# Table-lookup pipeline spread over both tiles of a pair, with a staging buffer for looked-up rows and two small buffers folded into existing ones

A Trainium2 kernel in raw Bass, reviewed for correctness before it was run.

## The reference

~~~python
import numpy as np
import jax
import jax.numpy as jnp
def _softmax(x, axis=-1):
    return jax.nn.softmax(x, axis=axis)
def _gelu(x):
    return jax.nn.gelu(x, approximate=True)
def _silu(x):
    return jax.nn.silu(x)
def _sigmoid(x):
    return jax.nn.sigmoid(x)
def _layernorm(x, axis=-1, eps=1e-05):
    m = jnp.mean(x, axis=axis, keepdims=True)
    v = jnp.var(x, axis=axis, keepdims=True)
    return (x - m) / jnp.sqrt(v + eps)
def _scatter_add(tgt, idx, src, axis=0):
    return tgt.at[idx].add(src)
def _segment_sum(src, seg, n):
    return jax.ops.segment_sum(src, seg, n)
kernel_name = 'mk_dlrm_tower_d1_rec_r8_e22437'
def setup_inputs(seed: int=0):
    np.random.seed(seed)
    _w = jnp.asarray
    def _rec_inputs():
        import jax
        import jax.numpy as jnp
        _tk = jax.random.key(seed)
        ids = jnp.stack([jax.random.randint(jax.random.fold_in(_tk, 200 + f), (2048,), 0, v, jnp.int32) for f, v in enumerate([12500, 12500, 1250, 125000, 12500, 12500, 1250, 12500, 1000, 1000, 1000, 1000, 12500, 1250, 12500, 1000, 1000, 1000, 1000, 1000, 12500, 12500, 1250, 1000, 1000, 1000])], axis=1)
        tbl_0 = 0.05 * jax.random.normal(jax.random.fold_in(_tk, 500 + 0), (12500, 128), jnp.float32)
        tbl_1 = 0.05 * jax.random.normal(jax.random.fold_in(_tk, 500 + 1), (12500, 128), jnp.float32)
        tbl_2 = 0.05 * jax.random.normal(jax.random.fold_in(_tk, 500 + 2), (1250, 128), jnp.float32)
        tbl_3 = 0.05 * jax.random.normal(jax.random.fold_in(_tk, 500 + 3), (125000, 128), jnp.float32)
        tbl_4 = 0.05 * jax.random.normal(jax.random.fold_in(_tk, 500 + 4), (12500, 128), jnp.float32)
        tbl_5 = 0.05 * jax.random.normal(jax.random.fold_in(_tk, 500 + 5), (12500, 128), jnp.float32)
        tbl_6 = 0.05 * jax.random.normal(jax.random.fold_in(_tk, 500 + 6), (1250, 128), jnp.float32)
        tbl_7 = 0.05 * jax.random.normal(jax.random.fold_in(_tk, 500 + 7), (12500, 128), jnp.float32)
        tbl_8 = 0.05 * jax.random.normal(jax.random.fold_in(_tk, 500 + 8), (1000, 128), jnp.float32)
        tbl_9 = 0.05 * jax.random.normal(jax.random.fold_in(_tk, 500 + 9), (1000, 128), jnp.float32)
        tbl_10 = 0.05 * jax.random.normal(jax.random.fold_in(_tk, 500 + 10), (1000, 128), jnp.float32)
        tbl_11 = 0.05 * jax.random.normal(jax.random.fold_in(_tk, 500 + 11), (1000, 128), jnp.float32)
        tbl_12 = 0.05 * jax.random.normal(jax.random.fold_in(_tk, 500 + 12), (12500, 128), jnp.float32)
        tbl_13 = 0.05 * jax.random.normal(jax.random.fold_in(_tk, 500 + 13), (1250, 128), jnp.float32)
        tbl_14 = 0.05 * jax.random.normal(jax.random.fold_in(_tk, 500 + 14), (12500, 128), jnp.float32)
        tbl_15 = 0.05 * jax.random.normal(jax.random.fold_in(_tk, 500 + 15), (1000, 128), jnp.float32)
        tbl_16 = 0.05 * jax.random.normal(jax.random.fold_in(_tk, 500 + 16), (1000, 128), jnp.float32)
        tbl_17 = 0.05 * jax.random.normal(jax.random.fold_in(_tk, 500 + 17), (1000, 128), jnp.float32)
        tbl_18 = 0.05 * jax.random.normal(jax.random.fold_in(_tk, 500 + 18), (1000, 128), jnp.float32)
        tbl_19 = 0.05 * jax.random.normal(jax.random.fold_in(_tk, 500 + 19), (1000, 128), jnp.float32)
        tbl_20 = 0.05 * jax.random.normal(jax.random.fold_in(_tk, 500 + 20), (12500, 128), jnp.float32)
        tbl_21 = 0.05 * jax.random.normal(jax.random.fold_in(_tk, 500 + 21), (12500, 128), jnp.float32)
        tbl_22 = 0.05 * jax.random.normal(jax.random.fold_in(_tk, 500 + 22), (1250, 128), jnp.float32)
        tbl_23 = 0.05 * jax.random.normal(jax.random.fold_in(_tk, 500 + 23), (1000, 128), jnp.float32)
        tbl_24 = 0.05 * jax.random.normal(jax.random.fold_in(_tk, 500 + 24), (1000, 128), jnp.float32)
        tbl_25 = 0.05 * jax.random.normal(jax.random.fold_in(_tk, 500 + 25), (1000, 128), jnp.float32)
        _rk = jax.random.fold_in(_tk, 7)
        r_dense_features = -0.000520686 + 1.00062 * jax.random.normal(jax.random.fold_in(_rk, 101), (2048, 128), jnp.float32)
        W_top1 = 0.0405887 * jax.random.normal(jax.random.fold_in(_tk, 801), (607, 512), jnp.float32)
        W_top2 = 0.0441942 * jax.random.normal(jax.random.fold_in(_tk, 802), (512, 256), jnp.float32)
        W_top3 = 0.0625 * jax.random.normal(jax.random.fold_in(_tk, 803), (256, 1), jnp.float32)
        b_top1 = jnp.zeros((512,), jnp.float32)
        b_top2 = jnp.zeros((256,), jnp.float32)
        return (r_dense_features, ids, tbl_0, tbl_1, tbl_2, tbl_3, tbl_4, tbl_5, tbl_6, tbl_7, tbl_8, tbl_9, tbl_10, tbl_11, tbl_12, tbl_13, tbl_14, tbl_15, tbl_16, tbl_17, tbl_18, tbl_19, tbl_20, tbl_21, tbl_22, tbl_23, tbl_24, tbl_25, W_top1, b_top1, W_top2, b_top2, W_top3)
    r_dense_features, ids, tbl_0, tbl_1, tbl_2, tbl_3, tbl_4, tbl_5, tbl_6, tbl_7, tbl_8, tbl_9, tbl_10, tbl_11, tbl_12, tbl_13, tbl_14, tbl_15, tbl_16, tbl_17, tbl_18, tbl_19, tbl_20, tbl_21, tbl_22, tbl_23, tbl_24, tbl_25, W_top1, b_top1, W_top2, b_top2, W_top3 = _rec_inputs()
    def _L0_rec_setup():
        import jax, jax.numpy as jnp
        import numpy as np
        F = 26
        N = F + 1
        _TRIU_I, _TRIU_J = np.triu_indices(N, k=1)
        key = jax.random.key(seed)
        k1, k2 = jax.random.split(key)
        B, D = (2048, 128)
        dense_features = jax.random.normal(k1, (B, D), dtype=jnp.float32)
        sparse_features = jax.random.normal(k2, (B, F, D), dtype=jnp.float32)
        return {'dense_features': dense_features, 'sparse_features': sparse_features}
    _L0_rec_all = _L0_rec_setup()
    _L0_rec_in = {k: v for k, v in _L0_rec_all.items() if k in ()}
    del _L0_rec_all
    return {'r_dense_features': r_dense_features, 'ids': ids, 'tbl_0': tbl_0, 'tbl_1': tbl_1, 'tbl_2': tbl_2, 'tbl_3': tbl_3, 'tbl_4': tbl_4, 'tbl_5': tbl_5, 'tbl_6': tbl_6, 'tbl_7': tbl_7, 'tbl_8': tbl_8, 'tbl_9': tbl_9, 'tbl_10': tbl_10, 'tbl_11': tbl_11, 'tbl_12': tbl_12, 'tbl_13': tbl_13, 'tbl_14': tbl_14, 'tbl_15': tbl_15, 'tbl_16': tbl_16, 'tbl_17': tbl_17, 'tbl_18': tbl_18, 'tbl_19': tbl_19, 'tbl_20': tbl_20, 'tbl_21': tbl_21, 'tbl_22': tbl_22, 'tbl_23': tbl_23, 'tbl_24': tbl_24, 'tbl_25': tbl_25, 'W_top1': W_top1, 'b_top1': b_top1, 'W_top2': W_top2, 'b_top2': b_top2, 'W_top3': W_top3}
def reference(r_dense_features, ids, tbl_0, tbl_1, tbl_2, tbl_3, tbl_4, tbl_5, tbl_6, tbl_7, tbl_8, tbl_9, tbl_10, tbl_11, tbl_12, tbl_13, tbl_14, tbl_15, tbl_16, tbl_17, tbl_18, tbl_19, tbl_20, tbl_21, tbl_22, tbl_23, tbl_24, tbl_25, W_top1, b_top1, W_top2, b_top2, W_top3):
    import jax
    import jax.numpy as jnp
    def _L0_rec_ref(dense_features, sparse_features):
        import jax, jax.numpy as jnp
        import numpy as np
        F = 26
        N = F + 1
        _TRIU_I, _TRIU_J = np.triu_indices(N, k=1)
        combined = jnp.concatenate([dense_features[:, None, :], sparse_features], axis=1)
        interactions = jnp.einsum('bnd,bmd->bnm', combined, combined)
        interactions_flat = interactions[:, _TRIU_I, _TRIU_J]
        return jnp.concatenate([dense_features, interactions_flat], axis=1)
    e = jnp.stack([tbl_0[ids[:, 0]], tbl_1[ids[:, 1]], tbl_2[ids[:, 2]], tbl_3[ids[:, 3]], tbl_4[ids[:, 4]], tbl_5[ids[:, 5]], tbl_6[ids[:, 6]], tbl_7[ids[:, 7]], tbl_8[ids[:, 8]], tbl_9[ids[:, 9]], tbl_10[ids[:, 10]], tbl_11[ids[:, 11]], tbl_12[ids[:, 12]], tbl_13[ids[:, 13]], tbl_14[ids[:, 14]], tbl_15[ids[:, 15]], tbl_16[ids[:, 16]], tbl_17[ids[:, 17]], tbl_18[ids[:, 18]], tbl_19[ids[:, 19]], tbl_20[ids[:, 20]], tbl_21[ids[:, 21]], tbl_22[ids[:, 22]], tbl_23[ids[:, 23]], tbl_24[ids[:, 24]], tbl_25[ids[:, 25]]], axis=1)
    z = _L0_rec_ref(r_dense_features, e)
    z = z.reshape(z.shape[0], -1)
    h = jnp.concatenate([z, r_dense_features], axis=1)
    h = jnp.maximum(h @ W_top1 + b_top1, 0.0)
    h = jnp.maximum(h @ W_top2 + b_top2, 0.0)
    y = h @ W_top3
    return y
_drawn_inputs = setup_inputs
def setup_inputs(seed=0):
    import zlib
    import numpy as np
    out = dict(_drawn_inputs(seed))
    spreads = {'b_top1': (0.0, 0.1), 'b_top2': (0.0, 0.1)}
    factors = {}
    for name, (base, spread) in spreads.items():
        noise = np.random.default_rng([zlib.crc32(name.encode()), seed]).standard_normal(out[name].shape)
        drawn = base * np.exp(spread * noise) if base else spread * noise
        out[name] = jnp.asarray(drawn.astype(out[name].dtype))
    for name, factor in factors.items():
        out[name] = (out[name] * factor).astype(out[name].dtype)
    return out
~~~

## The kernel before

This version passed the check below.

~~~python
import numpy as np
import concourse.bass as bass
from concourse import mybir
from contextlib import ExitStack
P = 128
D = 128
TABLES = 26
FEATURES = TABLES + 1
SLOT = 28
LOOKED = [8, 9, 10, 11, 15, 16, 17, 18]
GATHERED = [k for k in range(TABLES) if k not in LOOKED]
LOOKS = len(LOOKED)
PARTS = 8
GROUP_OF = 4
GROUPS = -(-len(GATHERED) // GROUP_OF)
STEPS = 2
IN_QUADRANT = P // STEPS // 4
SHIFTS = (FEATURES - 1) // 2
CHUNK_I = 9
CHUNKS = FEATURES // CHUNK_I
CHUNK_ROWS = CHUNK_I * SHIFTS
BANK = 512
H1 = 512
H2 = 256
L1 = H1 // P
L2 = H2 // P
def tables_of(group):
    return GATHERED[group * GROUP_OF:(group + 1) * GROUP_OF]
def runs_of(group):
    runs = []
    for n, k in enumerate(tables_of(group)):
        if runs and runs[-1][1] + runs[-1][2] == k:
            runs[-1][2] += 1
        else:
            runs.append([n, k, 1])
    return runs
def looks_after(group):
    return [r for r in range(LOOKS) if 1 + r * (GROUPS - 1) // LOOKS == group]
def splits_after(group):
    return [n for n in range(LOOKS) if n * (GROUPS - 1) // LOOKS == group]
def build(nc, dense_t, ids, ids_t, tables, w1_dense, w1_pairs, b1, w2, b2, w3, y):
    fp32, fp32r, int32 = mybir.dt.float32, mybir.dt.float32r, mybir.dt.int32
    ALU = mybir.AluOpType
    ACT = mybir.ActivationFunctionType
    batch = ids.shape[0]
    tiles = batch // P
    assert batch % (2 * P) == 0 and tiles >= 6
    look_rows = tables[LOOKED[0]].shape[0] // PARTS
    assert all(tables[k].shape[0] == look_rows * PARTS for k in LOOKED)
    assert look_rows <= P and look_rows * PARTS <= 4096 and 2 <= LOOKS <= 8
    ctx = ExitStack()
    with ctx:
        def sbuf(name, shape, dt=fp32):
            return ctx.enter_context(nc.sbuf_tensor(name, shape, dt))
        def psum(name, shape):
            return ctx.enter_context(nc.psum_tensor(name, shape, fp32))
        def sem(name):
            return ctx.enter_context(nc.semaphore(name))
        rows = [sbuf(f"rows{u}", [P, len(GATHERED), D]) for u in range(2)]
        index = [sbuf(f"index{u}", [P, TABLES], int32) for u in range(2)]
        turned = sbuf("turned", [D, 2, P, SLOT])
        grams = [sbuf(f"grams{u}", [P, FEATURES, P]) for u in range(2)]
        pairs = [sbuf(f"pairs{u}", [P, CHUNKS, P]) for u in range(2)]
        hidden1 = sbuf("hidden1", [P, L1, P])
        hidden2 = sbuf("hidden2", [P, L2, P])
        y_row = sbuf("y_row", [LOOKS, batch])
        dense_sb = sbuf("dense_sb", [D, batch])
        identity = sbuf("identity", [P, P])
        look_ids_int = y_row[:].bitcast(int32)
        look_ids = sbuf("look_ids", [P, batch], fp32r)
        spreader = sbuf("spreader", [P, LOOKS, P], fp32r)
        row_number_int = sbuf("row_number_int", [P, PARTS], int32)
        row_number = sbuf("row_number", [P, PARTS])
        table_high = sbuf("table_high", [P, LOOKS, PARTS, D], fp32r)
        table_low = sbuf("table_low", [P, LOOKS, PARTS, D], fp32r)
        match = [sbuf(f"match{b}", [P, PARTS, 2 * P], fp32r) for b in range(2)]
        w1_dense_two = sbuf("w1_dense_two", [D, 2, H1])
        w1_dense_sum = w1_dense_two[:, 0, :]
        w1_pairs_sb = sbuf("w1_pairs_sb", [CHUNK_ROWS, CHUNKS, H1])
        w2_sb = sbuf("w2_sb", [P, L1, H2])
        w3_sb = sbuf("w3_sb", [P, L2])
        b1_sb = sbuf("b1_sb", [P, L1])
        b2_sb = sbuf("b2_sb", [P, L2])
        scratch = [nc.dram_tensor(f"scratch{u}", (FEATURES, FEATURES + SHIFTS, P), fp32).ap() for u in range(2)]
        def raw_table(n):
            place = turned[0:look_rows, 1] if n < 2 else grams[(n - 2) // 3][0:look_rows]
            at = (n if n < 2 else (n - 2) % 3) * PARTS * D
            return place.rearrange("p a b -> p (a b)")[:, at:at + PARTS * D]
        turn_ps = [psum(f"turn_ps{b}", [P, BANK]) for b in range(2)]
        gram_ps = [psum(f"gram_ps{b}", [P, BANK]) for b in range(2)]
        layer1_ps = psum("layer1_ps", [P, L1, P])
        layer23_ps = psum("layer23_ps", [P, BANK // P, P])
        layer2_ps = layer23_ps[:, 0:L2, :]
        layer3_ps = layer23_ps[0:1, L2, :]
        spread_ps = psum("spread_ps", [P, BANK])
        look_ps = psum("look_ps", [P, BANK])
        index_in = [sem(f"index_in{u}") for u in range(2)]
        look_ids_in = sem("look_ids_in")
        raw_table_in = [sem(f"raw_table_in{n}") for n in range(LOOKS)]
        dense_in = sem("dense_in")
        weights_in = sem("weights_in")
        gathered = [[sem(f"gathered{u}_{g}") for g in range(GROUPS)] for u in range(2)]
        tiles_opened = sem("tiles_opened")
        zeroed = sem("zeroed")
        identity_made = sem("identity_made")
        look_constants_made = sem("look_constants_made")
        look_constants_ready = sem("look_constants_ready")
        look_ids_zero = sem("look_ids_zero")
        look_ids_ready = sem("look_ids_ready")
        tables_high = sem("tables_high")
        tables_split = sem("tables_split")
        weights_summed = sem("weights_summed")
        turn_done = [sem(f"turn_done{u}") for u in range(2)]
        turned_dve = sem("turned_dve")
        turned_act = sem("turned_act")
        spread_done = sem("spread_done")
        match_ready = sem("match_ready")
        look_done = sem("look_done")
        looked = sem("looked")
        gram_done = sem("gram_done")
        grams_dve = sem("grams_dve")
        grams_act = sem("grams_act")
        scratch_in = [sem(f"scratch_in{u}") for u in range(2)]
        pairs_in = [sem(f"pairs_in{u}") for u in range(2)]
        layer1_done = sem("layer1_done")
        hidden1_ready = sem("hidden1_ready")
        layer2_done = sem("layer2_done")
        hidden2_ready = sem("hidden2_ready")
        layer3_done = sem("layer3_done")
        y_copied = sem("y_copied")
        y_stored = sem("y_stored")
        WRITES, READS = 2 * 16, CHUNKS * 16
        def after(eng, sem, count):
            if not isinstance(count, int) or count > 0:
                eng.wait_ge(sem, count)
        def bank_of(u, group):
            return (GROUPS * u + group) % 2
        def groups_in_bank(bank, m, u, group):
            return GROUPS * m + (GROUPS * u + group + 1 - bank) // 2
        block = ctx.enter_context(nc.Block())
        @block.sync
        def _(sp):
            def known(value):
                return value if isinstance(value, int) else sp.snap(sp.to_reg(value))
            def load_index(m, u):
                first = known((2 * m + u) * P)
                after(sp, turn_done[u], known(GROUPS * m))
                sp.dma_start(index[u][:], ids[bass.ds(first, P), :]).then_inc(index_in[u], 16)
            def repack(m, u):
                t = 2 * m + u
                copied, reads, writes, layer1s = (
                    known(v) for v in (STEPS * (t + 1), READS * m, WRITES * (m + 1), t - 1))
                sp.wait_ge(grams_dve, copied)
                sp.wait_ge(grams_act, copied)
                after(sp, pairs_in[u], reads)
                sp.dma_start(scratch[u][:, 0:FEATURES, :], grams[u][0:FEATURES]).then_inc(scratch_in[u], 16)
                sp.dma_start(scratch[u][:, FEATURES:, :],
                             grams[u][0:FEATURES, 0:SHIFTS, :]).then_inc(scratch_in[u], 16)
                sp.wait_ge(scratch_in[u], writes)
                after(sp, layer1_done, layer1s)
                width = FEATURES + SHIFTS
                for c in range(CHUNKS):
                    first = c * CHUNK_I * (width + 1) + 1
                    skewed = bass.AP(scratch[u].tensor, first * P, [[(width + 1) * P, CHUNK_I], [P, SHIFTS], [1, P]])
                    sp.dma_start(pairs[u][0:CHUNK_ROWS, c, :], skewed).then_inc(pairs_in[u], 16)
            load_index(0, 0)
            load_index(0, 1)
            for n, k in enumerate(LOOKED):
                sp.dma_start(look_ids_int[n:n + 1, :], ids_t[k:k + 1, :]).then_inc(look_ids_in, 16)
            for n, k in enumerate(LOOKED):
                sp.dma_start(raw_table(n), tables[k].rearrange("(p c) d -> p (c d)", c=PARTS)).then_inc(
                    raw_table_in[n], 16)
            sp.dma_start(dense_sb[:], dense_t).then_inc(dense_in, 16)
            sp.dma_start(w1_dense_two[:], w1_dense).then_inc(weights_in, 16)
            sp.dma_start(w1_pairs_sb[:], w1_pairs).then_inc(weights_in, 16)
            sp.dma_start(b1_sb[:], b1).then_inc(weights_in, 16)
            sp.dma_start(w2_sb[:], w2).then_inc(weights_in, 16)
            sp.dma_start(b2_sb[:], b2).then_inc(weights_in, 16)
            sp.dma_start(w3_sb[:], w3).then_inc(weights_in, 16)
            for u in range(2):
                load_index(1, u)
                repack(0, u)
            with sp.Fori(2, tiles // 2) as m:
                for u in range(2):
                    load_index(m, u)
                    repack(m - 1, u)
            for u in range(2):
                repack(tiles // 2 - 1, u)
            sp.wait_ge(y_copied, tiles + 1)
            sp.dma_start(y, y_row[0:1, :]).then_inc(y_stored, 16)
            sp.wait_ge(y_stored, 16)
        @block.gpsimd
        def _(pool):
            def gather_tile(m, u):
                after(pool, turn_done[u], GROUPS * m)
                pool.wait_ge(index_in[u], 16 * (m + 1))
                pool.sem_inc(tiles_opened, 1)
                for group in range(GROUPS):
                    for n, k in enumerate(tables_of(group)):
                        pool.indirect_dma_start(
                            out=rows[u][:, group * GROUP_OF + n, :], out_offset=None, in_=tables[k],
                            in_offset=bass.IndirectOffsetOnAxis(ap=index[u][:, k:k + 1], axis=0),
                        ).then_inc(gathered[u][group], 16)
            nc.gpsimd.memset(identity[:], 0.0).then_inc(zeroed, 1)
            nc.gpsimd.memset(spreader[:].bitcast(fp32), 0.0).then_inc(zeroed, 1)
            pool.wait_ge(zeroed, 2)
            nc.gpsimd.affine_select(out=identity[:], in_=identity[:], compare_op=ALU.not_equal, fill=1.0,
                                    base=0, pattern=[[-1, P]], channel_multiplier=1).then_inc(identity_made, 1)
            nc.gpsimd.affine_select(out=spreader[:], in_=spreader[:].bitcast(fp32), compare_op=ALU.not_equal,
                                    fill=1.0, base=0, pattern=[[-1, LOOKS], [0, P]],
                                    channel_multiplier=1).then_inc(look_constants_made, 1)
            nc.gpsimd.iota(row_number_int[:], pattern=[[1, PARTS]], base=0,
                           channel_multiplier=PARTS).then_inc(look_constants_made, 1)
            gather_tile(0, 0)
            gather_tile(0, 1)
            with pool.Fori(1, tiles // 2) as m:
                gather_tile(m, 0)
                gather_tile(m, 1)
        @block.tensor
        def _(pe):
            def turn(m, u, group):
                bank = bank_of(u, group)
                after(pe, (turned_dve, turned_act)[bank], groups_in_bank(bank, m, u, group))
                ks = tables_of(group)
                pe.wait_ge(gathered[u][group], 16 * len(ks) * (m + 1))
                for n in range(len(ks)):
                    last = nc.tensor.transpose(turn_ps[bank][:, n * P:(n + 1) * P],
                                               rows[u][:, group * GROUP_OF + n, :], identity[:])
                last.then_inc(turn_done[u], 1)
            def spread(m, r):
                after(pe, match_ready, LOOKS * m + r)
                nc.tensor.matmul(spread_ps[:, 0:2 * P], spreader[:, r, :], look_ids[:, bass.ts(m, 2 * P)],
                                 start=True, stop=True).then_inc(spread_done, 1)
            def look(m, r):
                if r + 1 < LOOKS:
                    spread(m, r + 1)
                if isinstance(m, int):
                    pe.wait_ge(tables_split, r + 1)
                pe.wait_ge(match_ready, LOOKS * m + r + 1)
                after(pe, looked, LOOKS * m + r)
                for c in range(PARTS):
                    for part in (table_high, table_low):
                        last = nc.tensor.matmul(look_ps[:, 0:2 * P], part[0:look_rows, r, c, :],
                                                match[r % 2][0:look_rows, c, :],
                                                start=(c == 0 and part is table_high),
                                                stop=(c == PARTS - 1 and part is table_low))
                last.then_inc(look_done, 1)
            def gram(m, u, step):
                t = 2 * m + u
                if step == 0:
                    pe.wait_ge(turned_dve, groups_in_bank(0, m, u, GROUPS))
                    pe.wait_ge(turned_act, groups_in_bank(1, m, u, GROUPS))
                    pe.wait_ge(looked, LOOKS * (m + 1))
                after(pe, grams_dve, STEPS * t + step - 1)
                after(pe, grams_act, STEPS * t + step - 1)
                for s in range(4):
                    for x in range(IN_QUADRANT):
                        of_sample = turned[:, u, (step * 4 + s) * IN_QUADRANT + x, 0:FEATURES]
                        last = nc.tensor.matmul(
                            gram_ps[step][s * 32:s * 32 + FEATURES, x * FEATURES:(x + 1) * FEATURES],
                            of_sample, of_sample, start=True, stop=True)
                last.then_inc(gram_done, 1)
            def layer1(m, u):
                pe.wait_ge(pairs_in[u], READS * (m + 1))
                for o in range(L1):
                    nc.tensor.matmul(layer1_ps[:, o, :], w1_dense_sum[:, o * P:(o + 1) * P],
                                     dense_sb[:, bass.ts(2 * m + u, P)], start=True, stop=False)
                    for c in range(CHUNKS):
                        last = nc.tensor.matmul(layer1_ps[:, o, :], w1_pairs_sb[:, c, o * P:(o + 1) * P],
                                                pairs[u][0:CHUNK_ROWS, c, :],
                                                start=False, stop=(c == CHUNKS - 1))
                last.then_inc(layer1_done, 1)
            def layer2(m, u):
                t = 2 * m + u
                pe.wait_ge(hidden1_ready, t + 1)
                pe.wait_ge(y_copied, t + 1)
                for o in range(L2):
                    for c in range(L1):
                        last = nc.tensor.matmul(layer2_ps[:, o, :], w2_sb[:, c, o * P:(o + 1) * P],
                                                hidden1[:, c, :], start=(c == 0), stop=(c == L1 - 1))
                last.then_inc(layer2_done, 1)
            def layer3(m, u):
                pe.wait_ge(hidden2_ready, 2 * m + u + 1)
                for c in range(L2):
                    last = nc.tensor.matmul(layer3_ps, w3_sb[:, c:c + 1], hidden2[:, c, :],
                                            start=(c == 0), stop=(c == L2 - 1))
                last.then_inc(layer3_done, 1)
            def tile(m, u, grams=True, layers=True):
                gm = m - 1 + u
                if u == 0:
                    spread(m, 0)
                for group in range(GROUPS):
                    turn(m, u, group)
                    if grams and group < STEPS:
                        gram(gm, 1 - u, group)
                    if layers and group == GROUPS - 3:
                        layer1(m - 1, u)
                    if layers and group == GROUPS - 2:
                        layer2(m - 1, u)
                    if layers and group == GROUPS - 1:
                        layer3(m - 1, u)
                    if u == 0:
                        for r in looks_after(group):
                            look(m, r)
            pe.wait_ge(identity_made, 1)
            pe.wait_ge(look_ids_ready, 1)
            pe.wait_ge(look_constants_ready, 1)
            tile(0, 0, grams=False, layers=False)
            tile(0, 1, layers=False)
            pe.wait_ge(weights_summed, 1)
            pe.wait_ge(dense_in, 16)
            with pe.Fori(1, tiles // 2) as m:
                tile(m, 0)
                tile(m, 1)
            last_m = tiles // 2 - 1
            for step in range(STEPS):
                gram(last_m, 1, step)
            for u in range(2):
                layer1(last_m, u)
                layer2(last_m, u)
                layer3(last_m, u)
        def take_turned(eng, copy, done, m, u, group):
            eng.wait_ge(turn_done[u], GROUPS * m + group + 1)
            bank = turn_ps[bank_of(u, group)]
            for n, k, length in runs_of(group):
                last = copy(turned[:, u, :, 1 + k:1 + k + length],
                            bank[:, n * P:(n + length) * P].rearrange("d (f s) -> d s f", f=length))
            last.then_inc(done, 1)
        def take_gram(eng, copy, done, quadrants, m, u, step):
            eng.wait_ge(gram_done, STEPS * (2 * m + u) + step + 1)
            if step == 0:
                after(eng, scratch_in[u], WRITES * m)
            for s in quadrants:
                sample = (step * 4 + s) * IN_QUADRANT
                last = copy(grams[u][0:FEATURES, :, sample:sample + IN_QUADRANT],
                            gram_ps[step][s * 32:s * 32 + FEATURES, 0:IN_QUADRANT * FEATURES].rearrange(
                                "i (x j) -> i j x", j=FEATURES))
            last.then_inc(done, 1)
        @block.vector
        def _(dve):
            def matches(m, r):
                dve.wait_ge(spread_done, LOOKS * m + r + 1)
                before = LOOKS * m + r - 2 if r >= 2 else LOOKS * (m - 1) + max(
                    q for q in range(LOOKS) if q % 2 == r)
                after(dve, look_done, before + 1)
                shape = [look_rows, PARTS, 2 * P]
                nc.vector.tensor_tensor(
                    match[r % 2][0:look_rows], spread_ps[0:look_rows, 0:2 * P].unsqueeze(1).broadcast_to(shape),
                    row_number[0:look_rows].unsqueeze(2).broadcast_to(shape),
                    ALU.is_equal).then_inc(match_ready, 1)
            def split_low(n):
                dve.wait_ge(tables_high, n + 1)
                nc.vector.tensor_tensor(table_low[0:look_rows, n].rearrange("p c d -> p (c d)"), raw_table(n),
                                        table_high[0:look_rows, n].bitcast(fp32).rearrange("p c d -> p (c d)"),
                                        ALU.subtract).then_inc(tables_split, 1)
            def relu2(m, u):
                dve.wait_ge(layer2_done, 2 * m + u + 1)
                for o in range(L2):
                    last = nc.vector.tensor_scalar(hidden2[:, o, :], layer2_ps[:, o, :], b2_sb[:, o:o + 1], 0.0,
                                                   ALU.add, ALU.max)
                last.then_inc(hidden2_ready, 1)
            def copy_y(m, u):
                t = 2 * m + u
                dve.wait_ge(layer3_done, t + 1)
                nc.vector.tensor_copy(y_row[0:1, bass.ts(t, P)], layer3_ps).then_inc(y_copied, 1)
            def take_steps(m, u, step):
                take_gram(dve, nc.vector.tensor_copy, grams_dve, (0, 1), m, u, step)
            def tile(m, u, grams=True, layers=True, split=False):
                gm = m - 1 + u
                if u == 0:
                    matches(m, 0)
                for group in range(GROUPS):
                    if bank_of(u, group) == 0:
                        take_turned(dve, nc.vector.tensor_copy, turned_dve, m, u, group)
                    if grams and group < STEPS:
                        take_steps(gm, 1 - u, group)
                    if layers and group == GROUPS - 2:
                        relu2(m - 1, u)
                    if layers and group == GROUPS - 1:
                        copy_y(m - 1, u)
                    if split:
                        for n in splits_after(group):
                            split_low(n)
                    if u == 0:
                        for r in looks_after(group):
                            if r + 1 < LOOKS:
                                matches(m, r + 1)
            dve.sem_inc(y_copied, 1)
            nc.vector.memset(look_ids[:].bitcast(fp32), 0.0).then_inc(look_ids_zero, 1)
            dve.wait_ge(look_constants_made, 2)
            nc.vector.tensor_copy(row_number[:], row_number_int[:]).then_inc(look_constants_ready, 1)
            dve.wait_ge(look_ids_zero, 1)
            dve.wait_ge(look_ids_in, 16 * LOOKS)
            nc.vector.tensor_copy(look_ids[0:LOOKS], look_ids_int).then_inc(look_ids_ready, 1)
            dve.wait_ge(look_constants_ready, 1)
            tile(0, 0, grams=False, layers=False, split=True)
            dve.wait_ge(weights_in, 6 * 16)
            nc.vector.tensor_tensor(w1_dense_sum, w1_dense_two[:, 0, :], w1_dense_two[:, 1, :],
                                    ALU.add).then_inc(weights_summed, 1)
            tile(0, 1, layers=False)
            with dve.Fori(1, tiles // 2) as m:
                tile(m, 0)
                tile(m, 1)
            last_m = tiles // 2 - 1
            for step in range(STEPS):
                take_steps(last_m, 1, step)
            for u in range(2):
                relu2(last_m, u)
                copy_y(last_m, u)
        @block.scalar
        def _(act):
            def relu1(m, u):
                act.wait_ge(layer1_done, 2 * m + u + 1)
                for o in range(L1):
                    last = nc.scalar.activation(hidden1[:, o, :], layer1_ps[:, o, :], ACT.Relu,
                                                bias=b1_sb[:, o:o + 1])
                last.then_inc(hidden1_ready, 1)
            def split_high(n):
                act.wait_ge(raw_table_in[n], 16)
                nc.scalar.copy(table_high[0:look_rows, n].rearrange("p c d -> p (c d)"),
                               raw_table(n)).then_inc(tables_high, 1)
            def take_look(m, r):
                act.wait_ge(look_done, LOOKS * m + r + 1)
                if isinstance(m, int) and r == 0:
                    act.wait_ge(dense_in, 16)
                    act.wait_ge(tables_split, 2)
                if r == 0:
                    nc.scalar.copy(turned[:, :, :, 0],
                                   dense_sb[:, bass.ts(m, 2 * P)].rearrange("d (u s) -> d u s", u=2))
                nc.scalar.copy(turned[:, :, :, 1 + LOOKED[r]],
                               look_ps[:, 0:2 * P].rearrange("d (u s) -> d u s", u=2)).then_inc(looked, 1)
            def take_steps(m, u, step):
                take_gram(act, nc.scalar.copy, grams_act, (2, 3), m, u, step)
            def tile(m, u, grams=True, layers=True, split=False):
                gm = m - 1 + u
                for group in range(GROUPS):
                    if bank_of(u, group) == 1:
                        take_turned(act, nc.scalar.copy, turned_act, m, u, group)
                    if grams and group < STEPS:
                        take_steps(gm, 1 - u, group)
                    if layers and group == GROUPS - 3:
                        relu1(m - 1, u)
                    if split:
                        for n in splits_after(group):
                            split_high(n)
                    if u == 0:
                        for r in looks_after(group):
                            take_look(m, r)
            tile(0, 0, grams=False, layers=False, split=True)
            tile(0, 1, layers=False)
            act.wait_ge(weights_in, 6 * 16)
            with act.Fori(1, tiles // 2) as m:
                tile(m, 0)
                tile(m, 1)
            last_m = tiles // 2 - 1
            for step in range(STEPS):
                take_steps(last_m, 1, step)
            for u in range(2):
                relu1(last_m, u)
def kernel(**inputs):
    import concourse.bacc as bacc
    from concourse.bass_utils import run_bass_kernel_spmd
    a = {name: np.ascontiguousarray(value) for name, value in inputs.items()}
    w1, w2, w3 = a["W_top1"], a["W_top2"], a["W_top3"]
    batch = a["ids"].shape[0]
    n_pairs = FEATURES * (FEATURES - 1) // 2
    w1_dense = np.stack([w1[:D], w1[D + n_pairs:]], axis=1)
    row_of = {}
    for i in range(FEATURES):
        for j in range(i + 1, FEATURES):
            row_of[i, j] = D + len(row_of)
    order = [row_of[min(i, (i + s) % FEATURES), max(i, (i + s) % FEATURES)]
             for i in range(FEATURES) for s in range(1, SHIFTS + 1)]
    w1_pairs = w1[order].reshape(CHUNKS, CHUNK_ROWS, H1).transpose(1, 0, 2)
    arrays = {
        "dense_t": a["r_dense_features"].T, "ids": a["ids"], "ids_t": a["ids"].T,
        **{f"table{k}": a[f"tbl_{k}"] for k in range(TABLES)},
        "w1_dense": w1_dense, "w1_pairs": w1_pairs, "b1": a["b_top1"].reshape(L1, P).T,
        "w2": w2.reshape(L1, P, H2).transpose(1, 0, 2), "b2": a["b_top2"].reshape(L2, P).T,
        "w3": w3.reshape(L2, P).T,
    }
    arrays = {name: np.ascontiguousarray(v) for name, v in arrays.items()}
    nc = bacc.Bacc("TRN2", target_bir_lowering=False, num_devices=1)
    ap = {name: nc.dram_tensor(f"in_{name}", v.shape, mybir.dt.from_np(v.dtype), kind="ExternalInput").ap()
          for name, v in arrays.items()}
    y = nc.dram_tensor("out_y", (1, batch), mybir.dt.float32, kind="ExternalOutput").ap()
    build(nc, ap["dense_t"], ap["ids"], ap["ids_t"], [ap[f"table{k}"] for k in range(TABLES)],
          ap["w1_dense"], ap["w1_pairs"], ap["b1"], ap["w2"], ap["b2"], ap["w3"], y)
    result = run_bass_kernel_spmd(nc, [{f"in_{name}": v for name, v in arrays.items()}], core_ids=[0])
    return result.results[0]["out_y"].reshape(batch, 1)
~~~

## The change

The one-hot lookups of the eight small tables were all done in the first tile of each pair. The change runs them as one continuous pipeline, four per tile, with the first half of the next pair's lookups done one tile ahead. Results are staged in `looked_sb` and moved into `turned` by one `unpack` per pair, so lookups no longer wait for `turned` to be free. The space comes from `y_row`, which moves into an idle partition of `grams[0]`, and from the integer ids, which move into `turned` before its first use.

~~~diff
--- before.py
+++ after.py
@@ -33,12 +33,12 @@
             runs[-1][2] += 1
         else:
             runs.append([n, k, 1])
     return runs
-def looks_after(group):
-    return [r for r in range(LOOKS) if 1 + r * (GROUPS - 1) // LOOKS == group]
-def splits_after(group):
-    return [n for n in range(LOOKS) if n * (GROUPS - 1) // LOOKS == group]
+def looks_after(m, u, group):
+    first = [(m + 1, r) for r in range(LOOKS // 2)] if u else [(m, r) for r in range(LOOKS // 2, LOOKS)]
+    looks = [(0, r) for r in range(LOOKS)] if isinstance(m, int) and m + u == 0 else first
+    return [look for n, look in enumerate(looks) if n * (GROUPS - 1) // len(looks) == group]
 def build(nc, dense_t, ids, ids_t, tables, w1_dense, w1_pairs, b1, w2, b2, w3, y):
     fp32, fp32r, int32 = mybir.dt.float32, mybir.dt.float32r, mybir.dt.int32
     ALU = mybir.AluOpType
     ACT = mybir.ActivationFunctionType
@@ -46,9 +46,10 @@
     tiles = batch // P
     assert batch % (2 * P) == 0 and tiles >= 6
     look_rows = tables[LOOKED[0]].shape[0] // PARTS
     assert all(tables[k].shape[0] == look_rows * PARTS for k in LOOKED)
-    assert look_rows <= P and look_rows * PARTS <= 4096 and 2 <= LOOKS <= 8
+    assert look_rows <= P and look_rows * PARTS <= 4096 and 2 <= LOOKS <= 8 and LOOKS % 2 == 0
+    assert FEATURES < 32 and batch <= FEATURES * P and batch <= P * SLOT
     ctx = ExitStack()
     with ctx:
         def sbuf(name, shape, dt=fp32):
             return ctx.enter_context(nc.sbuf_tensor(name, shape, dt))
@@ -62,18 +63,19 @@
         grams = [sbuf(f"grams{u}", [P, FEATURES, P]) for u in range(2)]
         pairs = [sbuf(f"pairs{u}", [P, CHUNKS, P]) for u in range(2)]
         hidden1 = sbuf("hidden1", [P, L1, P])
         hidden2 = sbuf("hidden2", [P, L2, P])
-        y_row = sbuf("y_row", [LOOKS, batch])
+        y_row = grams[0][32:33].rearrange("p a b -> p (a b)")[:, 0:batch]
         dense_sb = sbuf("dense_sb", [D, batch])
         identity = sbuf("identity", [P, P])
-        look_ids_int = y_row[:].bitcast(int32)
+        look_ids_int = turned[0:LOOKS, 0].rearrange("p a b -> p (a b)")[:, 0:batch].bitcast(int32)
         look_ids = sbuf("look_ids", [P, batch], fp32r)
         spreader = sbuf("spreader", [P, LOOKS, P], fp32r)
         row_number_int = sbuf("row_number_int", [P, PARTS], int32)
         row_number = sbuf("row_number", [P, PARTS])
         table_high = sbuf("table_high", [P, LOOKS, PARTS, D], fp32r)
         table_low = sbuf("table_low", [P, LOOKS, PARTS, D], fp32r)
+        looked_sb = sbuf("looked_sb", [D, LOOKS, 2 * P])
         match = [sbuf(f"match{b}", [P, PARTS, 2 * P], fp32r) for b in range(2)]
         w1_dense_two = sbuf("w1_dense_two", [D, 2, H1])
         w1_dense_sum = w1_dense_two[:, 0, :]
         w1_pairs_sb = sbuf("w1_pairs_sb", [CHUNK_ROWS, CHUNKS, H1])
@@ -116,8 +118,9 @@
         spread_done = sem("spread_done")
         match_ready = sem("match_ready")
         look_done = sem("look_done")
         looked = sem("looked")
+        unpacked = sem("unpacked")
         gram_done = sem("gram_done")
         grams_dve = sem("grams_dve")
         grams_act = sem("grams_act")
         scratch_in = [sem(f"scratch_in{u}") for u in range(2)]
@@ -136,8 +139,12 @@
         def bank_of(u, group):
             return (GROUPS * u + group) % 2
         def groups_in_bank(bank, m, u, group):
             return GROUPS * m + (GROUPS * u + group + 1 - bank) // 2
+        def next_look(m, r):
+            return (m, r + 1) if r + 1 < LOOKS else (m + 1, 0)
+        def has_next(m, r):
+            return not (isinstance(m, int) and (m, r) == (tiles // 2 - 1, LOOKS - 1))
         block = ctx.enter_context(nc.Block())
         @block.sync
         def _(sp):
             def known(value):
@@ -186,9 +193,9 @@
                     repack(m - 1, u)
             for u in range(2):
                 repack(tiles // 2 - 1, u)
             sp.wait_ge(y_copied, tiles + 1)
-            sp.dma_start(y, y_row[0:1, :]).then_inc(y_stored, 16)
+            sp.dma_start(y, y_row).then_inc(y_stored, 16)
             sp.wait_ge(y_stored, 16)
         @block.gpsimd
         def _(pool):
             def gather_tile(m, u):
@@ -231,11 +238,11 @@
                 after(pe, match_ready, LOOKS * m + r)
                 nc.tensor.matmul(spread_ps[:, 0:2 * P], spreader[:, r, :], look_ids[:, bass.ts(m, 2 * P)],
                                  start=True, stop=True).then_inc(spread_done, 1)
             def look(m, r):
-                if r + 1 < LOOKS:
-                    spread(m, r + 1)
-                if isinstance(m, int):
+                if has_next(m, r):
+                    spread(*next_look(m, r))
+                if isinstance(m, int) and m == 0:
                     pe.wait_ge(tables_split, r + 1)
                 pe.wait_ge(match_ready, LOOKS * m + r + 1)
                 after(pe, looked, LOOKS * m + r)
                 for c in range(PARTS):
@@ -249,9 +256,9 @@
                 t = 2 * m + u
                 if step == 0:
                     pe.wait_ge(turned_dve, groups_in_bank(0, m, u, GROUPS))
                     pe.wait_ge(turned_act, groups_in_bank(1, m, u, GROUPS))
-                    pe.wait_ge(looked, LOOKS * (m + 1))
+                    pe.wait_ge(unpacked, m + 1)
                 after(pe, grams_dve, STEPS * t + step - 1)
                 after(pe, grams_act, STEPS * t + step - 1)
                 for s in range(4):
                     for x in range(IN_QUADRANT):
@@ -284,36 +291,37 @@
                 for c in range(L2):
                     last = nc.tensor.matmul(layer3_ps, w3_sb[:, c:c + 1], hidden2[:, c, :],
                                             start=(c == 0), stop=(c == L2 - 1))
                 last.then_inc(layer3_done, 1)
-            def tile(m, u, grams=True, layers=True):
+            def tile(m, u, grams=True, layers=True, looks=True):
                 gm = m - 1 + u
-                if u == 0:
-                    spread(m, 0)
                 for group in range(GROUPS):
                     turn(m, u, group)
+                    if looks:
+                        for look_of in looks_after(m, u, group):
+                            look(*look_of)
                     if grams and group < STEPS:
                         gram(gm, 1 - u, group)
                     if layers and group == GROUPS - 3:
                         layer1(m - 1, u)
                     if layers and group == GROUPS - 2:
                         layer2(m - 1, u)
                     if layers and group == GROUPS - 1:
                         layer3(m - 1, u)
-                    if u == 0:
-                        for r in looks_after(group):
-                            look(m, r)
             pe.wait_ge(identity_made, 1)
             pe.wait_ge(look_ids_ready, 1)
             pe.wait_ge(look_constants_ready, 1)
+            spread(0, 0)
             tile(0, 0, grams=False, layers=False)
             tile(0, 1, layers=False)
             pe.wait_ge(weights_summed, 1)
             pe.wait_ge(dense_in, 16)
-            with pe.Fori(1, tiles // 2) as m:
+            last_m = tiles // 2 - 1
+            with pe.Fori(1, last_m) as m:
                 tile(m, 0)
                 tile(m, 1)
-            last_m = tiles // 2 - 1
+            tile(last_m, 0)
+            tile(last_m, 1, looks=False)
             for step in range(STEPS):
                 gram(last_m, 1, step)
             for u in range(2):
                 layer1(last_m, u)
@@ -339,11 +347,9 @@
         @block.vector
         def _(dve):
             def matches(m, r):
                 dve.wait_ge(spread_done, LOOKS * m + r + 1)
-                before = LOOKS * m + r - 2 if r >= 2 else LOOKS * (m - 1) + max(
-                    q for q in range(LOOKS) if q % 2 == r)
-                after(dve, look_done, before + 1)
+                after(dve, look_done, LOOKS * m + r - 1)
                 shape = [look_rows, PARTS, 2 * P]
                 nc.vector.tensor_tensor(
                     match[r % 2][0:look_rows], spread_ps[0:look_rows, 0:2 * P].unsqueeze(1).broadcast_to(shape),
                     row_number[0:look_rows].unsqueeze(2).broadcast_to(shape),
@@ -361,48 +367,48 @@
                 last.then_inc(hidden2_ready, 1)
             def copy_y(m, u):
                 t = 2 * m + u
                 dve.wait_ge(layer3_done, t + 1)
-                nc.vector.tensor_copy(y_row[0:1, bass.ts(t, P)], layer3_ps).then_inc(y_copied, 1)
+                nc.vector.tensor_copy(y_row[:, bass.ts(t, P)], layer3_ps).then_inc(y_copied, 1)
             def take_steps(m, u, step):
                 take_gram(dve, nc.vector.tensor_copy, grams_dve, (0, 1), m, u, step)
-            def tile(m, u, grams=True, layers=True, split=False):
+            def tile(m, u, grams=True, layers=True, looks=True):
                 gm = m - 1 + u
-                if u == 0:
-                    matches(m, 0)
                 for group in range(GROUPS):
                     if bank_of(u, group) == 0:
                         take_turned(dve, nc.vector.tensor_copy, turned_dve, m, u, group)
+                    if looks:
+                        for look_of in looks_after(m, u, group):
+                            if not grams:
+                                split_low(look_of[1])
+                            if has_next(*look_of):
+                                matches(*next_look(*look_of))
                     if grams and group < STEPS:
                         take_steps(gm, 1 - u, group)
                     if layers and group == GROUPS - 2:
                         relu2(m - 1, u)
                     if layers and group == GROUPS - 1:
                         copy_y(m - 1, u)
-                    if split:
-                        for n in splits_after(group):
-                            split_low(n)
-                    if u == 0:
-                        for r in looks_after(group):
-                            if r + 1 < LOOKS:
-                                matches(m, r + 1)
             dve.sem_inc(y_copied, 1)
             nc.vector.memset(look_ids[:].bitcast(fp32), 0.0).then_inc(look_ids_zero, 1)
             dve.wait_ge(look_constants_made, 2)
             nc.vector.tensor_copy(row_number[:], row_number_int[:]).then_inc(look_constants_ready, 1)
             dve.wait_ge(look_ids_zero, 1)
             dve.wait_ge(look_ids_in, 16 * LOOKS)
             nc.vector.tensor_copy(look_ids[0:LOOKS], look_ids_int).then_inc(look_ids_ready, 1)
             dve.wait_ge(look_constants_ready, 1)
-            tile(0, 0, grams=False, layers=False, split=True)
+            matches(0, 0)
+            tile(0, 0, grams=False, layers=False)
             dve.wait_ge(weights_in, 6 * 16)
             nc.vector.tensor_tensor(w1_dense_sum, w1_dense_two[:, 0, :], w1_dense_two[:, 1, :],
                                     ALU.add).then_inc(weights_summed, 1)
             tile(0, 1, layers=False)
-            with dve.Fori(1, tiles // 2) as m:
+            last_m = tiles // 2 - 1
+            with dve.Fori(1, last_m) as m:
                 tile(m, 0)
                 tile(m, 1)
-            last_m = tiles // 2 - 1
+            tile(last_m, 0)
+            tile(last_m, 1, looks=False)
             for step in range(STEPS):
                 take_steps(last_m, 1, step)
             for u in range(2):
                 relu2(last_m, u)
@@ -420,40 +426,45 @@
                 nc.scalar.copy(table_high[0:look_rows, n].rearrange("p c d -> p (c d)"),
                                raw_table(n)).then_inc(tables_high, 1)
             def take_look(m, r):
                 act.wait_ge(look_done, LOOKS * m + r + 1)
-                if isinstance(m, int) and r == 0:
-                    act.wait_ge(dense_in, 16)
-                    act.wait_ge(tables_split, 2)
-                if r == 0:
-                    nc.scalar.copy(turned[:, :, :, 0],
-                                   dense_sb[:, bass.ts(m, 2 * P)].rearrange("d (u s) -> d u s", u=2))
-                nc.scalar.copy(turned[:, :, :, 1 + LOOKED[r]],
-                               look_ps[:, 0:2 * P].rearrange("d (u s) -> d u s", u=2)).then_inc(looked, 1)
+                nc.scalar.copy(looked_sb[:, r, :], look_ps[:, 0:2 * P]).then_inc(looked, 1)
+            def unpack(m):
+                act.wait_ge(looked, LOOKS * (m + 1))
+                for n in range(LOOKS):
+                    nc.scalar.copy(turned[:, :, :, 1 + LOOKED[n]],
+                                   looked_sb[:, n, :].rearrange("d (u s) -> d u s", u=2))
+                nc.scalar.copy(turned[:, :, :, 0],
+                               dense_sb[:, bass.ts(m, 2 * P)].rearrange("d (u s) -> d u s", u=2)).then_inc(
+                                   unpacked, 1)
             def take_steps(m, u, step):
                 take_gram(act, nc.scalar.copy, grams_act, (2, 3), m, u, step)
-            def tile(m, u, grams=True, layers=True, split=False):
+            def tile(m, u, grams=True, layers=True, looks=True):
                 gm = m - 1 + u
                 for group in range(GROUPS):
                     if bank_of(u, group) == 1:
                         take_turned(act, nc.scalar.copy, turned_act, m, u, group)
+                    if looks:
+                        for look_of in looks_after(m, u, group):
+                            if not grams:
+                                split_high(look_of[1])
+                            take_look(*look_of)
                     if grams and group < STEPS:
                         take_steps(gm, 1 - u, group)
                     if layers and group == GROUPS - 3:
                         relu1(m - 1, u)
-                    if split:
-                        for n in splits_after(group):
-                            split_high(n)
-                    if u == 0:
-                        for r in looks_after(group):
-                            take_look(m, r)
-            tile(0, 0, grams=False, layers=False, split=True)
+                    if u == 0 and group == GROUPS - 2:
+                        unpack(m)
+            act.wait_ge(dense_in, 16)
+            tile(0, 0, grams=False, layers=False)
             tile(0, 1, layers=False)
             act.wait_ge(weights_in, 6 * 16)
-            with act.Fori(1, tiles // 2) as m:
+            last_m = tiles // 2 - 1
+            with act.Fori(1, last_m) as m:
                 tile(m, 0)
                 tile(m, 1)
-            last_m = tiles // 2 - 1
+            tile(last_m, 0)
+            tile(last_m, 1, looks=False)
             for step in range(STEPS):
                 take_steps(last_m, 1, step)
             for u in range(2):
                 relu1(last_m, u)
~~~

## The check

The check is the build for the chip, then a run in the instruction-level simulator with its race detector on. The run must end, and the outputs must be finite and agree with the reference within bounds. The ways it can end:

A. it passes
B. a data race: two accesses to the same memory (SBUF, PSUM or DRAM) that nothing orders, a PSUM bank conflict among them
C. a semaphore race: a wait that different increments can meet, or an increment or clear that is not ordered with a wait and can change what the wait sees
D. deadlock or hang: instructions wait on each other for ever, whether the build finds the cycle, the simulator stops, or the run times out
E. NaN or inf turns up in an output or on the way
F. wrong values: finite, but they differ from the reference by more than the check allows
G. a read of memory that was never written or still holds another tile's data, or an access out of bounds
H. the build refuses the kernel: no space, an operand or instruction that the hardware rules do not allow, or a check of the builder such as low-precision accumulation
I. the chip stops the program with an error

## The review, before the run

The numbers are 5 groups, 8 looks, 16 tiles and `last_m` = 7. Look (m, r) has index i = 8m + r.

**Schedule.** Tile (0,0) does looks 0..7, two in each of groups 0..3. Every `u == 1` tile but the last does (m+1, 0..3) and every later `u == 0` tile does (m, 4..7). The loop covers m = 1..6, `tile(last_m, 0)` ends at (7,7), and `has_next` is false there on PE and DVE alike. That gives 64 spreads, 64 matches and 64 looks.

**Lookup handshakes.**
- `spread` i waits for `match_ready` ≥ i, so `spread_ps` has been read.
- `matches` i waits for `look_done` ≥ i-1, so look i-2 has released `match[r % 2]`. This also holds across m, because 8 is even.
- `look` i waits for `looked` ≥ i, so ACT has emptied `look_ps`.

**Start-up deadlock.** In group 0, ACT runs `split_high(0)`, `take_look(0,0)`, `split_high(1)`, `take_look(0,1)`. DVE runs `split_low(0)`, `matches(0,1)`, `split_low(1)`, `matches(0,2)`. PE issues the next spread before its `tables_split` wait, so each wait is fed by earlier work. No cycle appears.

**`turned`.** `unpack(m)` writes both halves in group 3 of tile (m,0). The preceding `take_look(m,7)` waited for a look that follows gram(m-1,1) steps 0 and 1 on PE, so old reads are finished. Both grams of pair m wait with `pe.wait_ge(unpacked, m + 1)`. Gathered slots and looked slots are disjoint.

**Removed wait `tables_split, 2`.** Raw tables 0 and 1 lie in `turned[:, 1]`. `unpack(0)` waits for `looked` ≥ 8, and PE's look r waited for `tables_split` ≥ r+1. The raw reads are therefore ordered before the overwrite.

**Ids in `turned[0:8, 0]`.** 2048 columns fit in 3584, and the raw tables use the other half. DVE reads the ids before `look_ids_ready`, which PE awaits before its first turn. Every writer of that half follows a turn or a look.

**`y_row` in partition 32 of `grams[0]`.** 2048 columns fit in 3456. `take_gram` and `repack` touch partitions 0..26 only. Raw tables 2..4 do cover partition 32, but the first `copy_y` waits for a layer 3 that PE issues after all eight `tables_split` waits. A shift from partition 0 to 32 is on a quadrant boundary, like the existing gram copies in the other direction.

**`looked_sb`, the least trusted place.**
- The read after write is guarded by `act.wait_ge(looked, LOOKS * (m + 1))`.
- The write after read is thinner. `take_look(m+1,0)` overwrites slot 0, which `unpack(m)` read. PE's look(m+1,0) comes before the gram that waits for `unpacked`, so no semaphore links the two.
- Both accesses are on ACT, and the Trainium skill's page "TensorE: Matmul & The Clock Gate" says that ACT is a strict FIFO. Eight more unpack copies and a `take_turned` lie between them, so the read precedes the write.
- Only a detector that rejects program order for a same-engine write after read would object.
- Look(m+1,1) onward follows the `unpacked` wait in gram(m,0), so the other slots have a semaphore chain.

**Steady state.** ACT needs nothing from PE beyond look(m,7) to finish `unpack(m)`, so gram(m,0) cannot be stuck. The relu, layer and repack counts are unchanged, and splitting the last pair out of the loop leaves the totals as they were.

**Space and PSUM.** The old `y_row` took 8192 bytes per partition and `looked_sb` takes 8192, so the total stays near 206,640 bytes. The PSUM tensors are unchanged. ACT reads `look_ps` while PE may write only other banks.

**Initialisation and numerics.** Slot 27 of `turned` is never read, all 2048 columns of `y_row` are written, and `dense_in` is awaited before ACT's first tile. The high/low table arithmetic and accumulation order are the same, with only one extra fp32 copy.

Chances: A 0.72, B 0.15, C 0.02, D 0.04, E 0.01, F 0.02, G 0.01, H 0.03, I 0.00.

Forecast: A.

## The result

The version failed with a data race.

~~~text
RaceCondition: Single-core race (core 0)
WRITE(looked_sb) without proper synchronization with prior op READ(looked_sb) which is Activation instruction #19, but this WRITE is only synchronized with Activation instructions through #18.
Prior Instruction I-2531 : ACT TensorCopy wait:S[looked]>=8 out=[dt.float32@turned_set+9:[[7168, 128], [28, 256]]] in=[dt.float32@looked_sb_set:[[2048, 128], [1, 256]]] 
Current Instruction I-2543 : ACT TensorCopy wait:S[look_done]>=9 out=[dt.float32@looked_sb_set:[[2048, 128], [1, 256]]] in=[dt.float32@look_ps_set:[[512, 128], [1, 256]]]  update:S[looked]++1
~~~

## The repair

A later version passed the same check. Against the failing version:

~~~diff
--- before.py
+++ after.py
@@ -426,6 +426,8 @@
                 nc.scalar.copy(table_high[0:look_rows, n].rearrange("p c d -> p (c d)"),
                                raw_table(n)).then_inc(tables_high, 1)
             def take_look(m, r):
+                if r == 0:
+                    after(act, unpacked, m)
                 act.wait_ge(look_done, LOOKS * m + r + 1)
                 nc.scalar.copy(looked_sb[:, r, :], look_ps[:, 0:2 * P]).then_inc(looked, 1)
             def unpack(m):
~~~

## Why

The fault is a same-engine write after read on `looked_sb`. In each pair, `unpack(m)` reads all eight slots. In every pair but the last, `take_look(m+1, 0)` then overwrites slot 0 in group 0 of tile (m,1). Both run on ACT, and no semaphore carries the read's completion to the write.

The message names this pair. The read waits for `looked` ≥ 8, which is `act.wait_ge(looked, LOOKS * (m + 1))` at m = 0. Its output offset 9 in `turned` is `1 + LOOKED[0]`, and its source is `looked_sb` at offset 0. It is therefore the first copy of `unpack(0)`. The write waits for `look_done` ≥ 9, which is `LOOKS * m + r + 1` for look (1,0).

The tool's numbers can be counted out from ACT's instructions in tile (0,0):
- Group 0 has two `split_high` and two `take_look` copies: #1 to #4.
- Group 1 has one `take_turned` copy, then two splits and two looks: #5 to #9.
- Group 2 has two splits and two looks: #10 to #13.
- Group 3 has one `take_turned` copy at #14, then two splits and two looks. `take_look(0,7)` is #18.
- `unpack(0)` follows, so its first copy is #19.

Now the chain into the write. `take_look(1,0)` waits for PE's look (1,0). That look waits in `after(pe, looked, LOOKS * m + r)` for `looked` ≥ 8, which #18 raised. So the write is proved to follow ACT through #18 and no further, as the message says. PE's turn before that look needs `turned_act` ≥ 2, which is only #14.

The semaphore that would prove more is `unpacked`, raised by the last copy of `unpack`. PE waits for it in `gram`. But the changed `tile` on PE calls `look(*look_of)` before `gram` in the same group, so look (1,0) precedes that wait. Look (1,1) is in group 1, after gram step 0, so slots 1 to 7 are chained. Only r = 0 is bare. By the code the same gap recurs at each later pair boundary, though the tool reports only the first.

The repair adds `if r == 0:` and `after(act, unpacked, m)` to `take_look`. Before writing slot 0 for pair m, ACT waits until `unpack(m-1)` has raised `unpacked` to m. For m = 0 the helper emits nothing. The increment sits on the ninth copy of `unpack`, after all the reads of `looked_sb`; a count on the last of a series is how the rest of the kernel signals too. Since `unpack(m-1)` stands earlier in ACT's own code, the wait cannot deadlock.

This is a real ordering, not a suppression, and every line of the repair belongs to it. It is the whole difference between the failing and the passing version, so the relocated `y_row`, the relocated ids and the re-spread look schedule all stand in the version that passed.

What is not settled is whether the bytes ever came out wrong. The run stopped on the missing order, not on a value.

## On a chip

Harm on a chip is unlikely: ACT is a strict FIFO by the Trainium skill's page "TensorE: Matmul & The Clock Gate", and by the code nine ACT copies (#20 to #28) lie between the read and the write. No page or run shown measures a same-engine write after read on ScalarE, so it is the checker that demonstrably objects, and safety without the wait is an inference.

## The review in hindsight

The review named the cause exactly: slot 0, `take_look(m+1,0)` against `unpack(m)`, and "no semaphore links the two". It then chose A, giving B only 0.15.

The step that went wrong is the use made of "so the read precedes the write". It took FIFO order on ACT as an ordering that the race detector would credit. The review even wrote "Only a detector that rejects program order for a same-engine write after read would object" and did not test that condition against the code.

The code held the evidence. A few lines away, `unpack` begins with `act.wait_ge(looked, LOOKS * (m + 1))`, where ACT waits for a semaphore that only ACT raises. The version that passed has `pool.wait_ge(zeroed, 2)` and `dve.wait_ge(look_constants_ready, 1)`, which are also waits on an engine's own increments. None of these would be needed if program order counted. They guard reads or rewrites after writes rather than a write after read, but they showed that queue order alone was not being relied on.

The Trainium skill's page "VectorE: DVE Perf Modes" also measures stale same-engine reads after writes without a semaphore, one of them on ScalarE, which speaks against equating issue order with completion.

## What to carry to other kernels

When a change adds a staging buffer that one engine both fills and drains, look for a semaphore from the drain back to the next fill, even though both sit in one queue; the race detector here did not accept program order for that pair. Trace the chains backwards from the overwriting instruction's wait, and from the waits before it on the same engine, and note the last instruction of its own engine that they prove finished. If that instruction stands before the read and no explicit drain instruction lies between the two accesses, a wait is missing. Check each slot separately, since a wait elsewhere in the schedule can cover all of them but the first.
